# A change to a kernel

A Trainium2 kernel in raw Bass for eight cores. Each change is traced through the code before it is run; then its result is given, and at the end why.

## The inputs

From the reference program:

~~~python
kernel_name = 'mk_seq_preln_d1_jaxref_2048_1afed4'
def setup_inputs(seed: int = 0):
    np.random.seed(seed)
    _w = jnp.asarray
    def _L0_attn_setup():
        import jax, jax.numpy as jnp
        import numpy as np
        HEADS = 16
        key = jax.random.key(seed)
        ks = jax.random.split(key, 5)
        B, T, D = (2, 2048, 2048)
        s = 0.02
        return {'x': jax.random.normal(ks[0], (B, T, D), dtype=jnp.float32), 'Wq': jax.random.normal(ks[1], (D, D), dtype=jnp.float32) * s, 'Wk': jax.random.normal(ks[2], (D, D), dtype=jnp.float32) * s, 'Wv': jax.random.normal(ks[3], (D, D), dtype=jnp.float32) * s, 'Wo': jax.random.normal(ks[4], (D, D), dtype=jnp.float32) * s}
    _L0_attn_in = _L0_attn_setup()
    def _L0_ffn_setup():
        import jax, jax.numpy as jnp
        import numpy as np
        NORM_EPS = 1e-05
        def _quant_input(x):
            s = 127.0 / jnp.clip(jnp.max(jnp.abs(x), axis=-1, keepdims=True), 1e-05, None)
            return jnp.clip(jnp.round(x * s), -128.0, 127.0) / s
        def _rmsnorm(x, w, eps):
            return x * jax.lax.rsqrt(jnp.mean(x * x, axis=-1, keepdims=True) + eps) * w
        key = jax.random.key(seed)
        k0, k1, k2 = jax.random.split(key, 3)
        dim, hidden = (2048, 5632)
        x = jax.random.normal(k0, (4, 2048, dim), dtype=jnp.float32)
        w13 = jax.random.normal(k1, (2 * hidden, dim), dtype=jnp.float32) * 0.02
        w2 = jax.random.normal(k2, (dim, hidden), dtype=jnp.float32) * 0.02
        norm_w = jnp.ones((hidden,), dtype=jnp.float32)
        return {'x': x, 'w13': w13, 'w2': w2, 'norm_w': norm_w}
    _L0_ffn_in = _L0_ffn_setup()
    _d = {
        "L0_attn_x": _L0_attn_in["x"],
        "L0_attn_Wq": _L0_attn_in["Wq"],
        "L0_attn_Wk": _L0_attn_in["Wk"],
        "L0_attn_Wv": _L0_attn_in["Wv"],
        "L0_attn_Wo": _L0_attn_in["Wo"],
        "L0_ffn_w13": _L0_ffn_in["w13"],
        "L0_ffn_w2": _L0_ffn_in["w2"],
        "L0_ffn_norm_w": _L0_ffn_in["norm_w"],
    }
    _x0 = _d["L0_attn_x"]
    _d["L0_attn_x"] = jax.random.normal(jax.random.fold_in(jax.random.key(seed), 1), (4, 2048, 2048), dtype=_x0.dtype)
    del _x0
    return _d
~~~

## The kernel

This version passes the check below.

~~~python
import contextlib
import numpy as np
import concourse.bass as bass
import concourse.mybir as mybir
from concourse.alu_op_type import AluOpType
from concourse.bass_utils import run_bass_kernel_spmd
F32 = mybir.dt.float32
BF16 = mybir.dt.bfloat16
AF = mybir.ActivationFunctionType
AX = mybir.AxisListType
ADD = AluOpType.add
SUB = AluOpType.subtract
MUL = AluOpType.mult
MAXOP = AluOpType.max
EPS = 1e-5
MAGIC = 12582912.0
RSCALE = 1.0 / 32.0
T, D, H, F = 2048, 2048, 16, 5632
TQ = T // 2
NB = T // 128
NQB = TQ // 128
DC = D // 128
FB = F // 128
NP = FB // 11
ISC = 1.0 / float(np.sqrt(T))
KIB = 1024
BASE = 16512
STEPS = []
for _i in range(NQB):
    if _i < 4:
        STEPS.append((_i, _i * 128, 512))
    STEPS.append((_i, max(512, _i * 128), TQ))
NS = len(STEPS)
FIRST = [k for k in range(NS) if STEPS[k][1] == STEPS[k][0] * 128]
PRE = []
for _b in range(NB):
    PRE.append([("V", 0, _b)])
    for _s, _at in enumerate((5, 8, 12, 15)):
        if _b == _at:
            PRE[_b].append(("K", 0, _s))
            if _s < 2:
                PRE[_b].append(("Q", 0, _s))
MAIN = []
for _h in range(H):
    m = []
    if _h < H - 1:
        m += [("K", _h + 1, 0), ("K", _h + 1, 2), ("Q", _h + 1, 0),
              ("Q", _h + 1, 1), ("K", _h + 1, 1), ("K", _h + 1, 3)]
        if _h % 4 == 0:
            m.insert(1, ("S", _h // 4, 0))
        g = _h // 4
        if g < 3 and _h % 4 < 3:
            lo, hi = ((0, 6), (6, 11), (11, 16))[_h % 4]
            m += [("V", g + 1, b) for b in range(lo, hi)]
    else:
        m += [("O", 0, 0), ("O", 1, 0)]
    MAIN.append(m)
UNITS = {"V": 16, "K": 16, "Q": 16, "S": 14, "O": 15}
TILES = [x for seg in PRE for x in seg] + [x for m in MAIN for x in m]
INDEX = {x: n for n, x in enumerate(TILES)}
def last_index(kind, a):
    return max(n for x, n in INDEX.items() if x[0] == kind and x[1] == a)
def proj_bank(n):
    return n if n < 4 else n % 2
def fill_counts(h):
    total = sum(UNITS[x[0]] for x in MAIN[h])
    return [(k + 1) * total // NS - k * total // NS for k in range(NS)]
def tiles_done(h, k):
    upto = sum(fill_counts(h)[:k + 1])
    before = upto - fill_counts(h)[k]
    out, at = [], 0
    for x in MAIN[h]:
        at += UNITS[x[0]]
        if before < at <= upto:
            out.append(x)
    return out
FT = [(0, 0), (1, 0), (0, 1), (1, 1)]
for _f in range(2, FB - 4):
    FT += [(_f, 0), (_f, 1)]
FT += [(_f, 0) for _f in range(FB - 4, FB)] + [(_f, 1) for _f in range(FB - 4, FB)]
NT = len(FT)
LAST_OF_HALF = [max(t for t in range(NT) if FT[t][1] == hf) for hf in range(2)]
LAST_OF_FB = [max(t for t in range(NT) if FT[t][0] == fb) for fb in range(FB)]
def build_program():
    nc = bass.Bass("TRN2", target_bir_lowering=False)
    xt_d = nc.dram_tensor("xt", [T, D], F32, kind="ExternalInput").ap()
    wqk_d = nc.dram_tensor("wqk", [H, 128, 2 * D], F32, kind="ExternalInput").ap()
    wv_d = nc.dram_tensor("wv", [4, 128, DC * 512], F32, kind="ExternalInput").ap()
    wo_d = nc.dram_tensor("wo", [4, 128, DC * 512], F32, kind="ExternalInput").ap()
    w13_d = nc.dram_tensor("w13", [FB, 128, 2 * D], F32, kind="ExternalInput").ap()
    w2_d = nc.dram_tensor("w2", [4, 128, FB * 512], F32, kind="ExternalInput").ap()
    nw_d = nc.dram_tensor("nw", [128, FB], F32, kind="ExternalInput").ap()
    id_d = nc.dram_tensor("ident", [128, 128], F32, kind="ExternalInput").ap()
    mask_d = nc.dram_tensor("masks", [128, 256], F32, kind="ExternalInput").ap()
    out_d = nc.dram_tensor("out", [TQ, D], F32, kind="ExternalOutput").ap()
    x1sp_d = nc.dram_tensor("x1sp", [TQ, D], F32, kind="ExternalOutput").ap()
    def place(name, offset, cols, dtype):
        return nc.alloc_sbuf_tensor_at(name, [128, cols], dtype, offset=BASE + offset)
    identb = place("identb", 0, 128, BF16)
    identf = place("identf", 256, 128, F32)
    masks = place("masks_sb", 768, 256, F32)
    onesb = place("onesb", 1792, 128, BF16)
    onesf = place("onesf", 2048, 128, F32)
    ind = place("ind", 2560, 64, BF16)
    cnt = place("cnt", 2688, 8, F32)
    epsc = place("epsc", 2720, 1, F32)
    nw = place("nw_sb", 2752, FB, F32)
    nw2 = place("nw2", 3904, FB, F32)
    bst = [place(f"bst{i}", 2944 + 96 * i, 24, F32) for i in range(2)]
    vsuf = [place(f"vsuf{i}", 3136 + 128 * i, 32, F32) for i in range(2)]
    cols = place("cols", 3392, 128, F32)
    mv = [cols[:, 2 * i:2 * i + 2] for i in range(2)]
    sd = [cols[:, 4 + i:5 + i] for i in range(2)]
    rstd = [cols[:, 6 + i:7 + i] for i in range(2)]
    nmr = [cols[:, 8 + i:9 + i] for i in range(2)]
    mx1 = cols[:, 10:11]
    s1 = [cols[:, 12 + i:13 + i] for i in range(2)]
    rs1 = cols[:, 16:24]
    rs2 = cols[:, 24:32]
    t3 = cols[:, 32:40]
    mx4 = cols[:, 40:44]
    ss4 = cols[:, 44:48]
    ms4 = cols[:, 48:52]
    sd4 = cols[:, 52:56]
    ri4 = cols[:, 56:60]
    kap4 = cols[:, 60:64]
    mt4 = cols[:, 64:68]
    s24 = cols[:, 68:72]
    sc4 = cols[:, 72:76]
    lnx = place("lnx", 4 * KIB, DC * T, BF16)
    att = place("att", 68 * KIB, H * TQ, BF16)
    vt = [place("vt0", 100 * KIB, NB * 512, BF16), place("vt1", 132 * KIB, NB * 512, BF16)]
    wv = place("wv_sb", 116 * KIB, DC * 512, BF16)
    wqk = [place(f"wqk{i}", (148 + 8 * i) * KIB, 2 * D, BF16) for i in range(2)]
    qf = [place(f"qf{i}", (164 + 2 * i) * KIB, TQ, BF16) for i in range(2)]
    kf = [place(f"kf{i}", (168 + 4 * i) * KIB, T, BF16) for i in range(2)]
    pvu = [place(f"pvu{i}", (176 + 2 * i) * KIB, 512, F32) for i in range(2)]
    zs = [place(f"zs{i}", (180 + 2 * i) * KIB, 512, F32) for i in range(2)]
    rz = [place(f"rz{i}", (184 + 2 * i) * KIB, 512, F32) for i in range(2)]
    eb = [place(f"eb{i}", (188 + 2 * i) * KIB, 1024, BF16) for i in range(3)]
    xin = [place(f"xin{i}", (68 + 8 * i) * KIB, D, F32) for i in range(3)]
    xhat = [place(f"xhat{i}", (92 + 4 * i) * KIB, D, BF16) for i in range(2)]
    wo = [place("wo0", 100 * KIB, DC * 512, BF16), place("wo1", 116 * KIB, DC * 512, BF16),
          place("wo2", 36 * KIB, DC * 512, BF16), place("wo3", 52 * KIB, DC * 512, BF16)]
    xqfm = place("xqfm", 4 * KIB, DC * TQ, BF16)
    x1s = [place(f"x1s{i}", (148 + 8 * i) * KIB, D, F32) for i in range(3)]
    yb = place("yb", 132 * KIB, D, F32)
    xq = [place(f"xq{i}", (140 + 4 * i) * KIB, D, BF16) for i in range(2)]
    arena = place("arena", 36 * KIB, FB * TQ, BF16)
    mxacc = place("mxacc", 124 * KIB, TQ, F32)
    sqacc = place("sqacc", 128 * KIB, TQ, F32)
    slab = [place(f"slab{i}", o * KIB, 2 * D, BF16) for i, o in enumerate((194, 186, 132, 140))]
    rt = [place(f"rt{i}", (172 + 2 * i) * KIB, 512, F32) for i in range(2)]
    ut = [place(f"ut{i}", (176 + 2 * i) * KIB, 512, F32) for i in range(2)]
    sq = [place(f"sq{i}", (180 + 2 * i) * KIB, 512, F32) for i in range(2)]
    sbc = place("sbc", 202 * KIB, TQ, F32)
    dg = place("dg", 170 * KIB, 512, F32)
    zt = [place(f"zt{i}", (194 + 2 * i) * KIB, 512, F32) for i in range(3)]
    w2s = [place(f"w2s{i}", o * KIB, 11 * 512, BF16)
           for i, o in enumerate((148, 4, 124, 172, 159, 15, 135, 183))]
    ot = [place(f"ot{i}", o * KIB, 512, F32)
          for i, o in enumerate((26, 28, 30, 32, 34, 146, 200, 170))]
    es = contextlib.ExitStack()
    PS = es.enter_context(nc.psum_tensor("PS", [128, 4096], F32))
    PSb = PS[:].bitcast(BF16)
    sem = lambda name: es.enter_context(nc.semaphore(name))
    def bank(b, w=512):
        return PS[:, b * 512: b * 512 + w]
    d_const = sem("d_const")
    d_constb = sem("d_constb")
    d_x = [sem(f"d_x{i}") for i in range(3)]
    d_wv0 = [sem(f"d_wv0{i}") for i in range(4)]
    d_wv = sem("d_wv")
    d_x0 = [sem(f"d_x0{i}") for i in range(4)]
    d_wqk = [sem(f"d_wqk{i}") for i in range(2)]
    d_wo = [sem(f"d_wo{i}") for i in range(4)]
    d_xr = [sem(f"d_xr{i}") for i in range(3)]
    d_sp = [sem(f"d_sp{i}") for i in range(3)]
    d_w13 = [sem(f"d_w13{i}") for i in range(4)]
    d_w2 = [sem(f"d_w2{i}") for i in range(8)]
    d_x1r = [sem(f"d_x1r{i}") for i in range(8)]
    d_out = [sem(f"d_out{i}") for i in range(8)]
    g_acc = sem("g_acc")
    a_sd = sem("a_sd")
    a_xh = sem("a_xh")
    a_pj = sem("a_pj")
    a_exp = sem("a_exp")
    a_sd2 = sem("a_sd2")
    a_y = sem("a_y")
    a_z = sem("a_z")
    a_r = sem("a_r")
    a_sq = sem("a_sq")
    a_sd4 = sem("a_sd4")
    v_const = sem("v_const")
    v_stat = sem("v_stat")
    v_rs = sem("v_rs")
    v_ev = sem("v_ev")
    v_mask = sem("v_mask")
    v_pvu = sem("v_pvu")
    v_att = sem("v_att")
    v_wo = sem("v_wo")
    v_st2 = sem("v_st2")
    v_rs2 = sem("v_rs2")
    v_s1 = sem("v_s1")
    v_xqr = sem("v_xqr")
    v_xq = sem("v_xq")
    v_u = sem("v_u")
    v_g = sem("v_g")
    v_mx = sem("v_mx")
    v_ms = sem("v_ms")
    v_dg = sem("v_dg")
    v_bc = sem("v_bc")
    v_q = sem("v_q")
    v_o = sem("v_o")
    p_t = sem("p_t")
    p_pj = sem("p_pj")
    p_s = sem("p_s")
    p_pv = sem("p_pv")
    p_wo = sem("p_wo")
    p_t2 = sem("p_t2")
    p_f = sem("p_f")
    p_st = sem("p_st")
    p_bc = sem("p_bc")
    p_o = sem("p_o")
    p_w2 = sem("p_w2")
    NPASS = 4
    AHEAD, FIRST_RUN, LAST_RUN = 10, 4, 11
    def out_tile(idx):
        p, b = divmod(idx, 8)
        return 2 * (p // 2) + b // 4, (p % 2) * 4 + b % 4
    def pass_order(p):
        if p == 0:
            order = [(f, b) for f in range(AHEAD) for b in range(4)]
            order += [(f, b) for f in range(AHEAD) for b in (4, 5)]
            order += [(f, b) for f in range(AHEAD) for b in (6, 7)]
        else:
            order = [(f, b) for b in range(8) for f in range(FIRST_RUN)]
        order += [(f, b) for f in range(AHEAD if p == 0 else FIRST_RUN, FB - LAST_RUN)
                  for b in range(8)]
        return order + [(f, b) for b in range(8) for f in range(FB - LAST_RUN, FB)]
    blk = es.enter_context(nc.Block())
    @blk.sync
    def sync_program(sy):
        for e in range(4):
            sy.dma_start(xin[0][:, e * 512:e * 512 + 512], xt_d[0:128, e * 512:e * 512 + 512]
                         ).then_inc(d_x0[e], 16)
        for b in range(1, NB):
            if b >= 3:
                sy.wait_ge(a_xh, b - 2)
            if b == 4:
                sy.dma_start(identf[:], id_d[:]).then_inc(d_const, 16)
                sy.dma_start(masks[:], mask_d[:]).then_inc(d_const, 16)
                sy.dma_start(nw[:], nw_d[:]).then_inc(d_const, 16)
            sy.dma_start(xin[b % 3][:], xt_d[b * 128:(b + 1) * 128, :]).then_inc(d_x[b % 3], 16)
        sy.wait_ge(p_pj, max(last_index("K", H - 1), last_index("Q", H - 1)) + 1)
        for tc in range(2):
            sy.dma_start(x1s[tc][:], xt_d[tc * 128:(tc + 1) * 128, :]).then_inc(d_xr[tc], 16)
        sy.wait_ge(p_s, H * NS)
        sy.dma_start(x1s[2][:], xt_d[256:384, :]).then_inc(d_xr[2], 16)
        for tc in range(NQB):
            sy.wait_ge(v_wo, 4 * tc + 4)
            sy.dma_start(x1sp_d[tc * 128:(tc + 1) * 128, :], x1s[tc % 3][:]).then_inc(d_sp[tc % 3], 16)
            if tc + 3 < NQB:
                sy.wait_ge(a_y, tc + 1)
                sy.wait_ge(d_sp[tc % 3], 16 * (tc // 3 + 1))
                sy.dma_start(x1s[tc % 3][:], xt_d[(tc + 3) * 128:(tc + 4) * 128, :]
                             ).then_inc(d_xr[tc % 3], 16)
        for i in range(3):
            sy.wait_ge(d_sp[i], 16 * len(range(i, NQB, 3)))
        sy.wait_ge(p_f, 2 * NT)
        for p in range(NPASS):
            for i in range(8):
                e, tc = out_tile(8 * p + i)
                if p >= 1:
                    sy.wait_ge(d_out[i], 16 * p)
                elif i == 7:
                    sy.wait_ge(p_bc, 2)
                sy.dma_start(ot[i][:], x1sp_d[tc * 128:(tc + 1) * 128, e * 512:(e + 1) * 512]
                             ).then_inc(d_x1r[i], 16)
            for i in range(8):
                e, tc = out_tile(8 * p + i)
                sy.wait_ge(v_o, 8 * p + i + 1)
                sy.dma_start(out_d[tc * 128:(tc + 1) * 128, e * 512:(e + 1) * 512], ot[i][:]
                             ).then_inc(d_out[i], 16)
        for i in range(8):
            sy.wait_ge(d_out[i], 16 * NPASS)
    @blk.gpsimd
    def gpsimd_program(g):
        g.dma_start(identb[:], id_d[:]).then_inc(d_constb, 16)
        for q in range(4):
            if q == 0:
                g.wait_ge(d_x0[1], 16)
            elif q < 3:
                g.wait_ge(d_x[q], 16)
            g.dma_start(wv[:, q * 2048:(q + 1) * 2048],
                        wv_d[0][:, q * 2048:(q + 1) * 2048]).then_inc(d_wv0[q], 16)
        g.wait_ge(d_x[0], 16)
        g.dma_start(wqk[0][:], wqk_d[0]).then_inc(d_wqk[0], 16)
        g.wait_ge(p_pj, 8)
        g.dma_start(wqk[1][:], wqk_d[1]).then_inc(d_wqk[1], 16)
        g.wait_ge(p_pj, last_index("V", 0) + 1)
        g.dma_start(wv[:], wv_d[1]).then_inc(d_wv, 16)
        for h in range(2, H):
            g.wait_ge(p_pj, max(last_index("K", h - 2), last_index("Q", h - 2)) + 1)
            g.dma_start(wqk[h % 2][:], wqk_d[h]).then_inc(d_wqk[h % 2], 16)
            if h in (4, 8):
                g.wait_ge(p_pj, last_index("V", h // 4) + 1)
                g.dma_start(wv[:], wv_d[h // 4 + 1]).then_inc(d_wv, 16)
            if h == 12:
                g.wait_ge(p_pj, last_index("V", 3) + 1)
                g.dma_start(wo[1][:], wo_d[1]).then_inc(d_wo[1], 16)
            if h == 13:
                g.wait_ge(p_pv, 12 * NS)
                g.dma_start(wo[0][:], wo_d[0]).then_inc(d_wo[0], 16)
        g.wait_ge(p_pj, max(last_index("K", H - 1), last_index("Q", H - 1)) + 1)
        g.dma_start(wo[2][:], wo_d[2]).then_inc(d_wo[2], 16)
        g.dma_start(wo[3][:], wo_d[3]).then_inc(d_wo[3], 16)
        g.wait_ge(p_pv, H * NS)
        g.dma_start(slab[0][:], w13_d[0]).then_inc(d_w13[0], 16)
        g.wait_ge(v_att, 2 * H)
        g.dma_start(slab[1][:], w13_d[1]).then_inc(d_w13[1], 16)
        g.wait_ge(p_t2, 2 * NQB)
        g.dma_start(slab[2][:], w13_d[2]).then_inc(d_w13[2], 16)
        g.dma_start(slab[3][:], w13_d[3]).then_inc(d_w13[3], 16)
        def load_w2(q, el, k):
            g.dma_start(w2s[4 * el + k][:], w2_d[2 * q + el][:, k * 5632:(k + 1) * 5632]
                        ).then_inc(d_w2[4 * el + k], 16)
        for t, (fb, hf) in enumerate(FT):
            g.wait_ge(a_sq, t + 1)
            acc = sqacc[:, hf * 512:hf * 512 + 512]
            if fb == 0:
                g.tensor_copy(acc, sq[t % 2][:]).then_inc(g_acc, 1)
            else:
                g.wait_ge(g_acc, t)
                g.tensor_tensor(acc, acc, sq[t % 2][:], op=ADD).then_inc(g_acc, 1)
            for nxt in range(4, FB):
                if LAST_OF_FB[nxt - 4] == t:
                    g.wait_ge(p_f, 2 * t + 2)
                    g.dma_start(slab[nxt % 4][:], w13_d[nxt]).then_inc(d_w13[nxt % 4], 16)
            if t in (40, 44):
                el = (t - 40) // 4
                g.wait_ge(v_xq, 2 * NQB)
                for i in range(3):
                    g.wait_ge(d_sp[i], 16 * len(range(i, NQB, 3)))
                load_w2(0, el, 0)
        g.wait_ge(p_f, 2 * NT)
        load_w2(0, 0, 1)
        load_w2(0, 1, 1)
        load_w2(0, 1, 2)
        g.wait_ge(p_st, 2)
        load_w2(0, 0, 2)
        g.wait_ge(g_acc, NT)
        g.wait_ge(v_mx, NT)
        load_w2(0, 0, 3)
        load_w2(0, 1, 3)
        for k in range(4):
            for el in range(2):
                if k < 3:
                    g.wait_ge(p_w2, 2 * k + el + 1)
                else:
                    g.wait_ge(p_o, 8 + 4 * el + 4)
                load_w2(1, el, k)
    @blk.tensor
    def tensor_program(t):
        def project(n):
            kind, a, b = TILES[n]
            pb = proj_bank(n)
            if n in (4, 5):
                t.wait_ge(a_pj, n - 3)
            elif n >= 6:
                t.wait_ge(a_pj, n - 1)
            if kind == "V":
                if a > 0:
                    t.wait_ge(d_wv, 16 * a)
                else:
                    t.wait_ge(v_ev, 2 * b + 2)
                for c in range(DC):
                    if a == 0 and c % 4 == 0:
                        t.wait_ge(d_wv0[c // 4], 16)
                    ins = t.matmul(bank(pb), lnx[:, c * T + b * 128:c * T + b * 128 + 128],
                                   wv[:, c * 512:c * 512 + 512], start=(c == 0), stop=(c == DC - 1))
                    if c == DC - 1:
                        ins.then_inc(p_pj, 1)
                    yield
            elif kind in ("K", "Q"):
                t.wait_ge(d_wqk[a % 2], 16 * (a // 2 + 1))
                if a == 0:
                    t.wait_ge(v_ev, 8 * b + 8)
                w0 = D if kind == "K" else 0
                for c in range(DC):
                    ins = t.matmul(bank(pb), wqk[a % 2][:, w0 + c * 128:w0 + c * 128 + 128],
                                   lnx[:, c * T + b * 512:c * T + b * 512 + 512],
                                   start=(c == 0), stop=(c == DC - 1))
                    if c == DC - 1:
                        ins.then_inc(p_pj, 1)
                    yield
            elif kind == "S":
                t.wait_ge(a_pj, last_index("V", a) + 1)
                k = 0
                for hh in range(4):
                    for i in range(1, NQB):
                        for blkno in (i, NQB + i):
                            ins = t.matmul(PS[:, pb * 512 + hh * 8:pb * 512 + hh * 8 + 8],
                                           vt[a % 2][:, blkno * 512 + hh * 128:blkno * 512 + hh * 128 + 128],
                                           ind[:, i * 8:i * 8 + 8],
                                           start=(k == 0), stop=(k == 55), skip_group_check=True)
                            k += 1
                            if k == 56:
                                ins.then_inc(p_pj, 1)
                            if k % 4 == 0:
                                yield
            else:
                t.wait_ge(d_wo[a], 16)
                t.wait_ge(v_att, 2 * (H - 2) + 1)
                for c in range(DC - 1):
                    t.matmul(bank(pb), att[:, c * TQ:c * TQ + 128],
                             wo[a][:, c * 512:c * 512 + 512], start=(c == 0), stop=False)
                    yield
        def transposes1(b):
            t.wait_ge(a_xh, b + 1)
            if b >= 2:
                t.wait_ge(v_ev, 2 * b - 2)
            for half in range(2):
                bo = (4 + 2 * (b % 2) + half) * 1024
                for i in range(8):
                    c = half * 8 + i
                    ins = t.transpose(PSb[:, bo + i * 128:bo + i * 128 + 128],
                                      xhat[b % 2][:, c * 128:c * 128 + 128], identb[:])
                ins.then_inc(p_t, 1)
        t.wait_ge(d_constb, 16)
        t.wait_ge(v_const, 1)
        transposes1(0)
        side = [project(b) for b in range(4)]
        for q in range(4):
            for b in range(4):
                for _ in range(4):
                    next(side[b])
                if q == 0 and b < 3:
                    transposes1(b + 1)
            if q == 2:
                transposes1(4)
        n = 4
        for b in range(4, NB):
            if b + 1 < NB:
                transposes1(b + 1)
            for _ in PRE[b]:
                for _u in project(n):
                    pass
                n += 1
        def fill_stream(first):
            for m in range(first, len(TILES)):
                yield from project(m)
        stream = fill_stream(n)
        for h in range(H):
            hh, vb = h % 4, vt[(h // 4) % 2]
            for k, (i, lo, hi) in enumerate(STEPS):
                K = h * NS + k
                w = hi - lo
                half = lo // 512
                if k == 0:
                    t.wait_ge(a_pj, max(last_index("K", h), last_index("Q", h)) + 1)
                    if h % 4 == 0:
                        t.wait_ge(a_pj, last_index("V", h // 4) + 1)
                t.wait_ge(a_exp, K)
                t.matmul(bank(2, w), kf[h % 2][:, i * 128:i * 128 + 128],
                         qf[h % 2][:, lo:hi], start=True, stop=True)
                t.matmul(bank(3, w), kf[h % 2][:, TQ + i * 128:TQ + i * 128 + 128],
                         qf[h % 2][:, lo:hi], start=True, stop=True).then_inc(p_s, 1)
                for _ in range(fill_counts(h)[k]):
                    next(stream)
                t.wait_ge(a_exp, K + 1)
                if i == 0 and h >= 1:
                    t.wait_ge(v_pvu, 2 * h - 1 + half)
                o0 = lo - half * 512
                last = (i == (3 if half == 0 else 7))
                e = eb[K % 3]
                for x in range(2):
                    t.matmul(PS[:, (4 + half) * 512 + o0:(4 + half) * 512 + o0 + w],
                             vb[:, (x * NQB + i) * 512 + hh * 128:(x * NQB + i) * 512 + hh * 128 + 128],
                             e[:, x * 512:x * 512 + w], start=(i == 0 and x == 0), stop=(last and x == 1))
                for x in range(2):
                    ins = t.matmul(PS[:, (6 + half) * 512 + o0:(6 + half) * 512 + o0 + w],
                                   onesb[:], e[:, x * 512:x * 512 + w],
                                   start=(i == 0 and x == 0), stop=(last and x == 1))
                ins.then_inc(p_pv, 1)
        def transposes2(tc):
            t.wait_ge(v_xqr, tc + 1)
            if tc >= 2:
                t.wait_ge(v_xq, 2 * tc - 2)
            else:
                t.wait_ge(v_pvu, 2 * H)
            for half in range(2):
                bo = (4 + 2 * (tc % 2) + half) * 1024
                for i in range(8):
                    c = half * 8 + i
                    ins = t.transpose(PSb[:, bo + i * 128:bo + i * 128 + 128],
                                      xq[tc % 2][:, c * 128:c * 128 + 128], identb[:])
                ins.then_inc(p_t2, 1)
        for tc in range(NQB):
            for e in range(4):
                n = tc * 4 + e
                t.wait_ge(d_wo[e], 16)
                if n in (2, 3):
                    t.wait_ge(a_exp, H * NS)
                if n >= 4:
                    t.wait_ge(v_wo, n - 3)
                for c in range(DC - 1 if n < 2 else 0, DC):
                    if c == DC - 1:
                        t.wait_ge(v_att, 2 * H - 1 if tc < 4 else 2 * H)
                    elif c == 0:
                        t.wait_ge(v_att, 2 * H - 3 if tc < 4 else 2 * H - 2)
                    ins = t.matmul(bank(n % 4), att[:, c * TQ + tc * 128:c * TQ + tc * 128 + 128],
                                   wo[e][:, c * 512:c * 512 + 512], start=(c == 0), stop=(c == DC - 1))
                ins.then_inc(p_wo, 1)
            if 1 <= tc < NQB - 1:
                transposes2(tc - 1)
        def stats_transposes(hf, b0):
            t.wait_ge(v_mx, LAST_OF_HALF[hf] + 1)
            for j in range(4):
                t.transpose(PS[:, b0 * 512 + j * 128:b0 * 512 + j * 128 + 128],
                            mxacc[:, hf * 512 + j * 128:hf * 512 + j * 128 + 128], identf[:])
            t.wait_ge(g_acc, LAST_OF_HALF[hf] + 1)
            for j in range(4):
                ins = t.transpose(PS[:, (b0 + 1) * 512 + j * 128:(b0 + 1) * 512 + j * 128 + 128],
                                  sqacc[:, hf * 512 + j * 128:hf * 512 + j * 128 + 128], identf[:])
            ins.then_inc(p_st, 1)
        def broadcast(hf, b0):
            t.wait_ge(v_dg, hf + 1)
            t.matmul(bank(b0), onesf[:], dg[:], start=True, stop=True).then_inc(p_bc, 1)
        t.wait_ge(d_const, 48)
        for ti, (fb, hf) in enumerate(FT):
            b0 = 2 * (ti % 4)
            t.wait_ge(d_w13[fb % 4], 16 * (fb // 4 + 1))
            t.wait_ge(v_xq, NQB if hf == 0 else 2 * NQB)
            if ti < 2:
                t.wait_ge(v_wo, 4 * NQB - 2 + 2 * ti)
            elif ti < 4:
                t.wait_ge(v_xq, 2 * NQB)
            else:
                t.wait_ge(a_r, ti - 3)
                t.wait_ge(v_u, ti - 3)
            if ti == NT - 1:
                t.wait_ge(v_bc, 1)
            for x in range(2):
                for c in range(DC):
                    ins = t.matmul(bank(b0 + x), slab[fb % 4][:, x * D + c * 128:x * D + c * 128 + 128],
                                   xqfm[:, c * TQ + hf * 512:c * TQ + hf * 512 + 512],
                                   start=(c == 0), stop=(c == DC - 1))
                    if ti == 0 and x == 0 and c == 7:
                        transposes2(NQB - 2)
                    if ti == 1 and x == 1 and c == 7:
                        transposes2(NQB - 1)
                ins.then_inc(p_f, 1)
            if ti == NT - 4:
                stats_transposes(0, 6)
            if ti == NT - 3:
                broadcast(0, 6)
        for p in range(NPASS):
            hf = p % 2
            begun, pieces = set(), set()
            for f, b in pass_order(p):
                slot = 4 * (b // 4) + f // 11
                if slot not in pieces:
                    pieces.add(slot)
                    t.wait_ge(d_w2[slot], 16 * (p // 2 + 1))
                if b not in begun:
                    begun.add(b)
                    if p >= 1:
                        t.wait_ge(v_o, 8 * (p - 1) + b + 1)
                    elif b < 6:
                        t.wait_ge(a_r, NT - 3 + b // 2)
                        t.wait_ge(v_u, NT - 3 + b // 2)
                    else:
                        t.wait_ge(v_bc, 2)
                if p < 2 and (b in (0, 4, 6) or f < FIRST_RUN):
                    t.wait_ge(v_q, hf * FB + f + 1)
                j = b % 4
                ins = t.matmul(bank(b),
                               arena[:, f * TQ + hf * 512 + j * 128:f * TQ + hf * 512 + j * 128 + 128],
                               w2s[slot][:, (f % 11) * 512:(f % 11) * 512 + 512],
                               start=(f == 0), stop=(f == FB - 1))
                if f == FB - 1:
                    ins.then_inc(p_o, 1)
                elif p == 1 and f % 11 == 10 and j == 3:
                    ins.then_inc(p_w2, 1)
                if p == 0 and (f, b) == (5, 3):
                    stats_transposes(1, 6)
                if p == 0 and (f, b) == (5, 5):
                    broadcast(1, 6)
    @blk.scalar
    def scalar_program(s):
        def evacuate(x):
            kind, a, b = x
            n = INDEX[x]
            pb = proj_bank(n)
            s.wait_ge(p_pj, n + 1)
            if kind == "V":
                s.activation(vt[a % 2][:, b * 512:b * 512 + 512], bank(pb), AF.Copy).then_inc(a_pj, 1)
            elif kind == "K":
                s.activation(kf[a % 2][:, b * 512:b * 512 + 512], bank(pb), AF.Copy).then_inc(a_pj, 1)
            elif kind == "Q":
                s.activation(qf[a % 2][:, b * 512:b * 512 + 512], bank(pb), AF.Copy).then_inc(a_pj, 1)
            else:
                if a >= 2:
                    s.wait_ge(v_pvu, 8 * (a - 1))
                s.activation(vsuf[a % 2][:], bank(pb, 32), AF.Copy).then_inc(a_pj, 1)
        s.wait_ge(v_const, 1)
        s.activation(cols[:, 124:125], epsc[:], AF.Sqrt)
        for b in range(NB + 2):
            if b < NB:
                s.wait_ge(v_stat, b + 1)
                s.activation(sd[b % 2], mv[b % 2][:, 1:2], AF.Sqrt, bias=epsc[:]).then_inc(a_sd, 1)
                s.wait_ge(v_rs, b + 1)
                if b >= 2:
                    s.wait_ge(p_t, 2 * b - 2)
                s.activation(xhat[b % 2][:], xin[b % 3][:], AF.Identity, bias=nmr[b % 2],
                             scale=rstd[b % 2]).then_inc(a_xh, 1)
            for c in range(0, 4) if b == 5 else range(b - 2, b - 1) if b >= 6 else ():
                for x in PRE[c]:
                    evacuate(x)
        for h in range(H):
            for k, (i, lo, hi) in enumerate(STEPS):
                K = h * NS + k
                w = hi - lo
                s.wait_ge(p_s, K + 1)
                if k in FIRST:
                    s.wait_ge(v_mask, h * NQB + i + 1)
                if K >= 3:
                    s.wait_ge(p_pv, K - 2)
                src = PS[:, 1024:2048].rearrange("p (x w) -> p x w", x=2)[:, :, 0:w]
                dst = eb[K % 3][:].rearrange("p (x w) -> p x w", x=2)[:, :, 0:w]
                s.activation(dst, src, AF.Exp, scale=ISC).then_inc(a_exp, 1)
                if h < H - 1:
                    for x in tiles_done(h, k):
                        evacuate(x)
        for tc in range(NQB):
            s.wait_ge(v_st2, tc + 1)
            s.activation(sd[tc % 2], mv[tc % 2][:, 1:2], AF.Sqrt, bias=epsc[:]).then_inc(a_sd2, 1)
            s.wait_ge(v_rs2, tc + 1)
            if tc >= 1:
                s.wait_ge(v_xqr, tc)
            s.activation(yb[:], x1s[tc % 3][:], AF.Identity, bias=nmr[tc % 2],
                         scale=rstd[tc % 2]).then_inc(a_y, 1)
            s.wait_ge(v_s1, tc + 1)
            s.activation(yb[:], yb[:], AF.Copy, scale=s1[tc % 2]).then_inc(a_z, 1)
        def square(ti):
            fb, hf = FT[ti]
            s.wait_ge(v_g, ti + 1)
            if ti >= 2:
                s.wait_ge(g_acc, ti - 1)
                s.wait_ge(v_mx, ti - 1)
            s.activation(sq[ti % 2][:], arena[:, fb * TQ + hf * 512:fb * TQ + hf * 512 + 512],
                         AF.Square).then_inc(a_sq, 1)
        for ti in range(NT):
            s.wait_ge(p_f, 2 * ti + 1)
            if ti >= 2:
                s.wait_ge(v_g, ti - 1)
            s.activation(rt[ti % 2][:], bank(2 * (ti % 4)), AF.Relu, scale=RSCALE).then_inc(a_r, 1)
            if ti >= 1:
                square(ti - 1)
            if ti == NT - 4:
                s.wait_ge(v_ms, 1)
                s.activation(mt4, mx4, AF.Sqrt)
                s.activation(sd4, ms4, AF.Sqrt, bias=epsc[:]).then_inc(a_sd4, 1)
        square(NT - 1)
        s.wait_ge(v_ms, 2)
        s.activation(mt4, mx4, AF.Sqrt)
        s.activation(sd4, ms4, AF.Sqrt, bias=epsc[:]).then_inc(a_sd4, 1)
    @blk.vector
    def vector_program(v):
        lnx3 = lnx[:].rearrange("p (c w) -> p c w", w=T)
        v.memset(epsc[:], EPS)
        v.memset(onesb[:], 1.0)
        v.memset(onesf[:], 1.0)
        v.memset(ind[:], 0.0)
        v.drain()
        for i in range(1, NQB):
            v.memset(ind[:, i * 8:i * 8 + i], 1.0)
        for j in range(NQB):
            v.memset(cnt[:, j:j + 1], 128.0 * (NB - 2 - 2 * j))
        v.drain()
        v.memset(cols[:, 126:128], 0.0).then_inc(v_const, 1)
        def evac_t1(b):
            for half in range(2):
                v.wait_ge(p_t, 2 * b + half + 1)
                bo = (4 + 2 * (b % 2) + half) * 1024
                v.tensor_copy(lnx3[:, half * 8:half * 8 + 8, b * 128:b * 128 + 128],
                              PSb[:, bo:bo + 1024].rearrange("p (c w) -> p c w", w=128)).then_inc(v_ev, 1)
        def moments(x, i, landed):
            for e in range(4):
                landed(e)
                v.bn_stats(bst[i][:, 6 * e:6 * e + 6], x[:, e * 512:e * 512 + 512])
            v.drain()
            return v.bn_aggr(mv[i], bst[i][:])
        def shift_scale(i):
            v.reciprocal(rstd[i], sd[i])
            v.drain()
            return v.scalar_tensor_tensor(nmr[i], mv[i][:, 0:1], -1.0, rstd[i], op0=MUL, op1=MUL)
        for b in range(NB):
            if b >= 2:
                v.wait_ge(a_xh, b - 1)
            if b == 0:
                moments(xin[0], 0, lambda e: v.wait_ge(d_x0[e], 16)).then_inc(v_stat, 1)
            else:
                v.wait_ge(d_x[b % 3], 16 * (b // 3 + (b % 3 > 0)))
                moments(xin[b % 3], b % 2, lambda e: None).then_inc(v_stat, 1)
            if b >= 1:
                evac_t1(b - 1)
            v.wait_ge(a_sd, b + 1)
            shift_scale(b % 2).then_inc(v_rs, 1)
        evac_t1(NB - 1)
        v.wait_ge(d_const, 48)
        v.tensor_tensor(nw2[:], nw[:], nw[:], op=MUL)
        def head_sums(h, half):
            g = h // 4
            last = 6 if half == 0 else NS - 1
            v.wait_ge(p_pv, h * NS + last + 1)
            if h % 4 == 0:
                v.wait_ge(a_pj, INDEX[("S", g, 0)] + 1)
            suf = vsuf[g % 2][:, (h % 4) * 8 + half * 4:(h % 4) * 8 + half * 4 + 4]
            v.tensor_tensor(pvu[half][:].rearrange("p (j w) -> p j w", w=128),
                            bank(4 + half).rearrange("p (j w) -> p j w", w=128),
                            suf.unsqueeze(2).to_broadcast([128, 4, 128]), op=ADD)
            v.tensor_tensor(zs[half][:].rearrange("p (j w) -> p j w", w=128),
                            bank(6 + half).rearrange("p (j w) -> p j w", w=128),
                            cnt[:, half * 4:half * 4 + 4].unsqueeze(2).to_broadcast([128, 4, 128]),
                            op=ADD).then_inc(v_pvu, 1)
        def head_recip(half, piece):
            if piece == 0:
                v.drain()
            v.reciprocal(rz[half][:, piece * 256:piece * 256 + 256],
                         zs[half][:, piece * 256:piece * 256 + 256])
        def head_out(h, half):
            v.drain()
            v.tensor_tensor(att[:, h * TQ + half * 512:h * TQ + half * 512 + 512],
                            pvu[half][:], rz[half][:], op=MUL).then_inc(v_att, 1)
        mask3 = masks[:].rearrange("p (x w) -> p x w", x=2)
        for h in range(H):
            for k, (i, lo, hi) in enumerate(STEPS):
                if k not in FIRST:
                    continue
                v.wait_ge(p_s, h * NS + k + 1)
                s3 = PS[:, 1024:2048].rearrange("p (x w) -> p x w", x=2)[:, :, 0:128]
                v.tensor_tensor(s3, s3, mask3, op=MUL).then_inc(v_mask, 1)
                if i == 0 and h >= 1:
                    head_sums(h - 1, 1)
                elif i in (1, 2) and h >= 1:
                    head_recip(1, i - 1)
                elif i == 3 and h >= 1:
                    head_out(h - 1, 1)
                elif i == 4:
                    head_sums(h, 0)
                elif i in (5, 6):
                    head_recip(0, i - 5)
                elif i == 7:
                    head_out(h, 0)
        head_sums(H - 1, 1)
        head_recip(1, 0)
        head_recip(1, 1)
        head_out(H - 1, 1)
        def evac_t2(tc):
            xq3 = xqfm[:].rearrange("p (c w) -> p c w", w=TQ)
            for half in range(2):
                v.wait_ge(p_t2, 2 * tc + half + 1)
                bo = (4 + 2 * (tc % 2) + half) * 1024
                v.tensor_copy(xq3[:, half * 8:half * 8 + 8, tc * 128:tc * 128 + 128],
                              PSb[:, bo:bo + 1024].rearrange("p (c w) -> p c w", w=128)).then_inc(v_xq, 1)
        def row_scale(tc):
            v.wait_ge(a_y, tc + 1)
            v.reduce_max(mx1, yb[:], axis=AX.X, apply_absolute_value=True)
            v.drain()
            v.tensor_scalar(rs1[:, tc:tc + 1], mx1, EPS, 1.0 / 127.0, op0=MAXOP, op1=MUL)
            v.drain()
            v.reciprocal(s1[tc % 2], rs1[:, tc:tc + 1]).then_inc(v_s1, 1)
        def round_row(tc):
            v.wait_ge(a_z, tc + 1)
            if tc >= 2:
                v.wait_ge(p_t2, 2 * tc - 2)
            v.tensor_scalar(xq[tc % 2][:], yb[:], MAGIC, MAGIC, op0=ADD, op1=SUB).then_inc(v_xqr, 1)
        for tc in range(NQB):
            x1 = x1s[tc % 3]
            for e in range(4):
                n = tc * 4 + e
                v.wait_ge(p_wo, n + 1)
                v.wait_ge(d_xr[tc % 3], 16 * (tc // 3 + 1))
                v.tensor_tensor(x1[:, e * 512:e * 512 + 512], bank(n % 4),
                                x1[:, e * 512:e * 512 + 512], op=ADD).then_inc(v_wo, 1)
                if tc >= 1 and e == 0:
                    row_scale(tc - 1)
                if tc >= 1 and e == 1:
                    round_row(tc - 1)
                v.wait_ge(v_wo, n + 1)
                v.bn_stats(bst[tc % 2][:, 6 * e:6 * e + 6], x1[:, e * 512:e * 512 + 512])
            v.drain()
            v.bn_aggr(mv[tc % 2], bst[tc % 2][:]).then_inc(v_st2, 1)
            v.wait_ge(a_sd2, tc + 1)
            shift_scale(tc % 2).then_inc(v_rs2, 1)
            if tc >= 1:
                evac_t2(tc - 1)
        row_scale(NQB - 1)
        round_row(NQB - 1)
        v.drain()
        v.tensor_tensor(t3, rs1, rs1, op=MUL)
        v.drain()
        v.scalar_tensor_tensor(t3, t3, 1.0 / (RSCALE * RSCALE), rs1, op0=MUL, op1=MUL)
        def gate(ti):
            fb, hf = FT[ti]
            g0 = arena[:, fb * TQ + hf * 512:fb * TQ + hf * 512 + 512]
            v.wait_ge(a_r, ti + 1)
            v.wait_ge(p_f, 2 * ti + 2)
            v.tensor_tensor(ut[ti % 2][:], bank(2 * (ti % 4) + 1), rt[ti % 2][:], op=MUL).then_inc(v_u, 1)
            if ti >= 1 and ti - 1 != LAST_OF_HALF[0]:
                peak(ti - 1)
            v.wait_ge(v_u, ti + 1)
            v.tensor_tensor(g0, ut[ti % 2][:], rt[ti % 2][:], op=MUL).then_inc(v_g, 1)
        def peak(ti):
            fb, hf = FT[ti]
            acc = mxacc[:, hf * 512:hf * 512 + 512]
            v.wait_ge(a_sq, ti + 1)
            if fb == 0:
                v.tensor_scalar(acc, sq[ti % 2][:], nw2[:, 0:1], None, op0=MUL).then_inc(v_mx, 1)
            else:
                v.wait_ge(v_mx, ti)
                v.scalar_tensor_tensor(acc, sq[ti % 2][:], nw2[:, fb:fb + 1], acc,
                                       op0=MUL, op1=MAXOP).then_inc(v_mx, 1)
        def scales(hf, b0):
            h4 = slice(hf * 4, hf * 4 + 4)
            v.wait_ge(p_st, hf + 1)
            v.reduce_max(mx4, bank(b0).rearrange("p (j w) -> p j w", w=128), axis=AX.X)
            v.reduce_sum(ss4, bank(b0 + 1).rearrange("p (j w) -> p j w", w=128), axis=AX.X)
            v.drain()
            v.scalar_tensor_tensor(ms4, ss4, 1.0 / F, t3[:, h4], op0=MUL, op1=MUL)
            v.drain()
            v.tensor_tensor(ms4, ms4, t3[:, h4], op=MUL).then_inc(v_ms, 1)
            v.wait_ge(a_sd4, hf + 1)
            v.reciprocal(ri4, sd4)
            v.drain()
            v.tensor_tensor(kap4, t3[:, h4], ri4, op=MUL)
            v.drain()
            v.tensor_tensor(mt4, mt4, kap4, op=MUL)
            v.drain()
            v.tensor_scalar(rs2[:, h4], mt4, EPS, 1.0 / 127.0, op0=MAXOP, op1=MUL)
            v.drain()
            v.reciprocal(s24, rs2[:, h4])
            v.drain()
            v.tensor_tensor(sc4, kap4, s24, op=MUL)
            v.drain()
            if hf == 1:
                v.wait_ge(p_bc, 1)
            for j in range(4):
                ins = v.tensor_scalar(dg[:, j * 128:j * 128 + 128], identf[:], sc4[:, j:j + 1], None, op0=MUL)
            ins.then_inc(v_dg, 1)
        def spread(hf, b0):
            v.wait_ge(p_bc, hf + 1)
            v.tensor_copy(sbc[:, hf * 512:hf * 512 + 512], bank(b0)).then_inc(v_bc, 1)
        nq = [0]
        def quantize(hf, f0, f1):
            for f in range(f0, f1 + 1):
                g0 = lambda x: arena[:, x * TQ + hf * 512:x * TQ + hf * 512 + 512]
                if f < f1:
                    v.scalar_tensor_tensor(zt[(hf * FB + f) % 3][:], g0(f), nw[:, f:f + 1],
                                           sbc[:, hf * 512:hf * 512 + 512], op0=MUL, op1=MUL)
                if f > f0:
                    v.drain()
                    v.tensor_scalar(g0(f - 1), zt[(hf * FB + f - 1) % 3][:], MAGIC, MAGIC,
                                    op0=ADD, op1=SUB).then_inc(v_q, 1)
                    nq[0] += 1
        def result(idx):
            tc = out_tile(idx)[1]
            v.wait_ge(p_o, idx + 1)
            v.wait_ge(d_x1r[idx % 8], 16 * (idx // 8 + 1))
            v.scalar_tensor_tensor(ot[idx % 8][:], bank(idx % 8), rs2[:, tc:tc + 1],
                                   ot[idx % 8][:], op0=MUL, op1=ADD).then_inc(v_o, 1)
        gate(0)
        evac_t2(NQB - 1)
        for ti in range(1, NT - 4):
            gate(ti)
        peak(LAST_OF_HALF[0])
        gate(NT - 4)
        scales(0, 6)
        gate(NT - 3)
        spread(0, 6)
        v.wait_ge(v_bc, 1)
        quantize(0, 0, 4)
        gate(NT - 2)
        quantize(0, 4, 8)
        gate(NT - 1)
        peak(NT - 1)
        quantize(0, 8, AHEAD)
        scales(1, 6)
        quantize(0, AHEAD, 12)
        spread(1, 6)
        quantize(0, 12, FB)
        v.wait_ge(v_bc, 2)
        quantize(1, 0, 8)
        for idx in range(8):
            result(idx)
        quantize(1, 8, FB)
        for idx in range(8, 8 * NPASS):
            result(idx)
    es.close()
    return nc
_PROG = []
def _get_prog():
    if not _PROG:
        _PROG.append(build_program())
    return _PROG[0]
def make_inputs(x, Wq, Wk, Wv, Wo, w13, w2, norm_w, n_cores=8):
    def rows_to_partitions(w, n):
        c = w.shape[0] // 128
        return np.ascontiguousarray(
            w.reshape(c, 128, w.shape[1] // n, n).transpose(2, 1, 0, 3)
        ).reshape(w.shape[1] // n, 128, c * n)
    wqk = np.ascontiguousarray(np.concatenate(
        [rows_to_partitions(Wq, 128), rows_to_partitions(Wk, 128)], axis=2))
    wv = rows_to_partitions(Wv, 512)
    wo = rows_to_partitions(Wo, 512)
    w13t = np.asarray(w13).T
    w13p = np.ascontiguousarray(np.concatenate(
        [rows_to_partitions(w13t[:, :F], 128), rows_to_partitions(w13t[:, F:], 128)], axis=2))
    w2p = rows_to_partitions(np.asarray(w2).T, 512)
    nw = np.ascontiguousarray(np.asarray(norm_w).reshape(FB, 128).T)
    ident = np.eye(128, dtype=np.float32)
    tri = np.triu(np.ones((128, 128), dtype=np.float32))
    in_maps, perms = [], []
    for c in range(n_cores):
        b, hb = c // 2, c % 2
        mine = [2 * j + hb for j in range(NQB)]
        other = [2 * j + (1 - hb) for j in range(NQB)]
        perm = np.concatenate([np.arange(g * 128, g * 128 + 128) for g in mine + other])
        perms.append(perm)
        mzz = np.full((128, 128), 0.0 if hb == 0 else 1.0, dtype=np.float32)
        in_maps.append({
            "xt": np.ascontiguousarray(x[b][perm]), "wqk": wqk, "wv": wv, "wo": wo,
            "w13": w13p, "w2": w2p, "nw": nw, "ident": ident,
            "masks": np.ascontiguousarray(np.concatenate([tri, mzz], axis=1)),
        })
    return in_maps, perms
def kernel(L0_attn_x, L0_attn_Wq, L0_attn_Wk, L0_attn_Wv, L0_attn_Wo,
           L0_ffn_w13, L0_ffn_w2, L0_ffn_norm_w):
    x = np.asarray(L0_attn_x, np.float32)
    prog = _get_prog()
    in_maps, perms = make_inputs(
        x, np.asarray(L0_attn_Wq, np.float32), np.asarray(L0_attn_Wk, np.float32),
        np.asarray(L0_attn_Wv, np.float32), np.asarray(L0_attn_Wo, np.float32),
        np.asarray(L0_ffn_w13, np.float32), np.asarray(L0_ffn_w2, np.float32),
        np.asarray(L0_ffn_norm_w, np.float32))
    res = run_bass_kernel_spmd(prog, in_maps, core_ids=list(range(8)))
    out = np.empty(x.shape, dtype=np.float32)
    for c in range(8):
        b = c // 2
        out[b][perms[c][:TQ]] = np.asarray(res.results[c]["out"], np.float32)
    return out
~~~

## The check

Each version is built for the chip and then run in the instruction-level simulator with its race detector on. The run must end, and the outputs must be finite and agree with the reference within bounds. A version can fail by a data race, a semaphore race, a deadlock, NaN or inf, wrong values, a read of memory that it has not written, or a refusal by the build. The simulator fills memory that was never written with NaN and refuses most reads of bytes that still belong to an earlier tile.

## Change 1, to the kernel above

~~~diff
--- before.py
+++ after.py
@@ -437,16 +437,17 @@
                     next(side[b])
                 if q == 0 and b < 3:
                     transposes1(b + 1)
-            if q == 2:
-                transposes1(4)
+        transposes1(4)
         n = 4
         for b in range(4, NB):
-            if b + 1 < NB:
+            if 6 <= b < NB - 1:
                 transposes1(b + 1)
             for _ in PRE[b]:
                 for _u in project(n):
                     pass
                 n += 1
+            if b < 6:
+                transposes1(b + 1)
         def fill_stream(first):
             for m in range(first, len(TILES)):
                 yield from project(m)
~~~

### Trace

1. Hunk, on the tensor queue only:
 - `transposes1(4)` moves from after round q == 2 of the side projections to after round q == 3. It touches banks 4 and 5, `xhat[0]` and `p_t`.
 - For b = 4 and 5, `transposes1(b + 1)` moves from before the projections of `PRE[b]` to after them. This touches banks 6/7 (tile 5), banks 4/5 (tile 6), `p_t`, `a_xh` and `v_ev`.
 - For b = 6 to 14 the transpose still comes first, and b = 15 has none, as before.

2. Numbering. Each `PRE[b]` for b = 0..4 holds one V, so n = 0..4 are V0..V4. `PRE[5]` holds V5, then `("K",0,0)` and `("Q",0,0)`, since `_s` = 0 is below 2: n = 5, 6, 7. The waits in `project` are `a_pj >= n - 3` for n = 4, 5 and `a_pj >= n - 1` from n = 6. So n=4 needs 1, n=5 needs 2, n=6 needs 5 and n=7 needs 6.

3. Does the later `transposes1(4)` starve the side rounds? Round q == 3 needs `d_wv0[3]`, whose gpsimd load follows `d_x[2]`, and the four side projections began with `v_ev` up to 8. `evac_t1(3)` runs in vector trip 4 after `p_t` 8, which `transposes1(3)` gives in round 0. Nothing in round 3 needs tile 4. Then `transposes1(4)` waits for `a_xh >= 5` and `v_ev >= 6`. Scalar trip 4 needs `v_rs` 5, which follows `evac_t1(3)`. Both are reachable, and `p_t` becomes 10.

4. Trip b = 4, n = 4: `a_pj >= 1` and `v_ev >= 10`. Vector trip 5 does moments, then `evac_t1(4)` on `p_t` 10 (`v_ev` = 10), then `shift_scale` (`v_rs` = 6). Scalar trip 5 writes `xhat[1]` after `p_t >= 8`, giving `a_xh` = 6, and evacuates `range(0, 4)`, giving `a_pj` = 4. So n = 4 runs in bank 0, already drained, and `p_pj` = 5. Then `transposes1(5)` waits for `a_xh >= 6` and `v_ev >= 8`, both met; `p_t` = 12. This trip completes.

5. Trip b = 5, n = 5: `a_pj >= 2` holds. `v_ev >= 12` comes from `evac_t1(5)` in vector trip 6, whose `p_t` 12 is present; `v_rs` = 7 follows. n = 5 runs and `p_pj` = 6. Scalar trip 6 waits for `v_rs` 7 and `p_t >= 10`, gives `a_xh` = 7, and evacuates `range(b - 2, b - 1)` = block 4 alone, that is n = 4. `a_pj` = 5.

6. n = 6 (K): `a_pj >= 5` holds, `v_ev >= 8` holds, `d_wqk[0]` is loaded after `d_x[0]`. It runs in bank 0 and `p_pj` = 7.

7. n = 7 (Q): `t.wait_ge(a_pj, n - 1)` asks for 6. Who gives the sixth increment? It is `evacuate` of n = 5, belonging to `PRE[5]`, which scalar reaches only in trip 7 (b - 2 = 5), after that trip's `s.wait_ge(v_rs, b + 1)` = 8.

8. Who gives `v_rs` = 8? Vector trip 7 does `moments`, then `evac_t1(b - 1)` = `evac_t1(6)`, and only after it `shift_scale(...).then_inc(v_rs, 1)`. `evac_t1(6)` begins with `v.wait_ge(p_t, 2 * 6 + 0 + 1)` = 13. `p_t` stands at 12; increments 13 and 14 come from `transposes1(6)`. In the new code that call is emitted by `if b < 6: transposes1(b + 1)` after all of `PRE[5]`, so behind n = 7 on the same tensor queue.

9. Is there another source? `p_t` is raised only in `transposes1`, `a_pj` only in `evacuate`. The main-phase evacuations follow the scalar b loop, so they cannot supply the sixth. The cycle is closed: tensor at n = 7 on `a_pj` 6, scalar trip 7 on `v_rs` 8, vector trip 7 on `p_t` 13, tensor again. In the old order `transposes1(6)` preceded n = 5, so `p_t` 14 was available. The queue cannot step past the wait: the Trainium skill's TensorE page allows only weight loads to be pulled ahead, with matmuls staying in program order.

10. Other places. `transposes1(5)` and later keep their own `v_ev` guards, so banks 4 to 7 are not overwritten before evacuation; `xhat` reuse keeps `p_t >= 2 * b - 2`. No race shows before the stall. Sync and gpsimd also run dry: sync waits for more `a_xh`, and gpsimd for `p_pj >= 8`, which n = 7 itself would have raised.

11. The first fault met is the three-engine wait cycle at n = 7. It depends on counts alone and so holds on every schedule. The forecast is a hang.

Verdict before the run: it deadlocks (chance of passing: 2 in 100).

### Result

The version deadlocked.

~~~text
DeadlockException: Deadlock detected!
simulate(): machine quiescent with 5 timeline(s) still parked — deadlock:
  Core 0: PE waits for ACT, ACT waits for DVE, DVE waits for PE.
  Core 0: PE is stuck at I-1032 (EventSemaphore, just before kernel.py:391): a_pj (Sem157) is 5 and must be >= 6. ACT I-11640 (Activation, kernel.py:599) would add 1, but comes 4 instructions after I-11636, where ACT is stuck; 158 more instructions would add to it.
  Core 0: ACT is stuck at I-11636 (EventSemaphore, just before kernel.py:617): v_rs (Sem167) is 7 and must be >= 8. DVE I-13519 (TensorScalarPtr, kernel.py:699) would add 1, but comes 7 instructions after I-13512, where DVE is stuck; 8 more instructions would add to it.
  Core 0: DVE is stuck at I-13512 (EventSemaphore, just before kernel.py:688): p_t (Sem186) is 12 and must be >= 13. PE I-1060 (Matmult, kernel.py:427) would add 1, but comes 28 instructions after I-1032, where PE is stuck; 19 more instructions would add to it.
  Core 0: PL is stuck at I-347 (EventSemaphore, just before kernel.py:300): p_pj (Sem187) is 7 and must be >= 8. PE I-1050 (Matmult, kernel.py:391) would add 1, but comes 18 instructions after I-1032, where PE is stuck; 156 more instructions would add to it.
  Core 0: SP is stuck at I-154 (EventSemaphore, just before kernel.py:254): a_xh (Sem156) is 7 and must be >= 8. ACT I-11638 (Activation, kernel.py:617) would add 1, but comes 2 instructions after I-11636, where ACT is stuck; 8 more instructions would add to it.
~~~

## Trying a fix

Steps 7 and 8 found this fault: PE waits for `a_pj` 6 (is 5), ACT for `v_rs` 8 (is 7), DVE for `p_t` 13 (is 12). A repair can issue `transposes1(6)` before n = 7; directly after V5 keeps it behind a projection.

~~~diff
--- before.py
+++ after.py
@@ -447,6 +447,6 @@
                     pass
                 n += 1
-            if b < 6:
-                transposes1(b + 1)
+                if n == b + 1:
+                    transposes1(b + 1)
         def fill_stream(first):
             for m in range(first, len(TILES)):
~~~

The test `n == b + 1` holds only after V4 and V5, so each tile is transposed once. `transposes1(6)` needs `a_xh` 7 and `v_ev` 10, both available before it. It gives `p_t` 14, so `v_rs` 8 and then `a_pj` 6 follow, releasing n = 7. From b = 6 the order is the original one. The risk is a count missed in the narrower lead; the guards on banks 4 to 7 and `xhat` are unchanged. Chance of passing: 95 in 100.

The patched version passed the check.

The run confirms that the patched order ends and agrees with the reference; it was not run on a chip. The patch cures the fault: `p_t` can now rise before n = 7. It gives up part of the change, since `transposes1(6)` no longer follows the K and Q tiles of `PRE[5]`. By the counts, the slot between n = 6 and n = 7 would also break the cycle and keep K in front; no run tested it.

## Why change 1 failed

The rule comes from the code: a queue stops at a wait, so a count hangs the program when it can only be raised by way of an instruction queued behind that wait. Before the change the same waits stood, but `transposes1(6)` came ahead of all of `PRE[5]`, so the other engines could move on. A chip would hang too, since the Trainium skill's hang page names unsatisfiable semaphore waits as a cause.

The trace in hindsight. The forecast was right, and by the real cause. Steps 7 and 8 decided it, and both hold. The message also bears out step 10's side claims, with the gpsimd queue at `p_pj` 7 of 8 and sync at `a_xh` 7 of 8. The failing run settles the absence of a race, in step 10, only up to the stall. The patched version moved only the call that step 8 names and passed, so no second fault was hidden behind the cycle in that order. No deciding step rested on left-out lines.

To carry over. When a change moves work that feeds one engine behind other work on the same queue, take every wait of the work now in front and follow its count through the other engines. If that count needs an increment from the moved instructions, as `a_pj` 6 needed `p_t` 13 here, the program hangs.
